# A change to a kernel

A Trainium2 kernel in raw Bass. Each change is traced through the code before it is run; then its result is given, and at the end why.

## The inputs

From the reference program:

~~~python
kernel_name = 'mk_recurrent_d1_jaxref_r2_63b9a3'
_drawn_inputs = setup_inputs
def setup_inputs(seed: int=0):
    np.random.seed(seed)
    _w = jnp.asarray
    def _L0_attn_setup():
        import jax, jax.numpy as jnp
        import numpy as np
        import math
        B, L, D, N = (8, 2048, 512, 16)
        key = jax.random.key(seed)
        k1, k2, k3, k4, k5, k6 = jax.random.split(key, 6)
        return {'x': jax.random.normal(k1, (B, L, D), dtype=jnp.float32), 'delta': jax.random.normal(k2, (D, N, 1), dtype=jnp.float32), 'alpha': jax.random.normal(k3, (D, N, 1), dtype=jnp.float32), 'beta': jax.random.normal(k4, (D, N, 1), dtype=jnp.float32), 'gamma': jax.random.normal(k5, (D, N), dtype=jnp.float32), 'omega': jax.random.normal(k6, (D,), dtype=jnp.float32)}
    _L0_attn_in = _L0_attn_setup()
    def _L0_ffn_setup():
        import jax, jax.numpy as jnp
        import numpy as np
        D_MODEL = 512
        NUM_EXPERTS = 8
        TOP_K = 2
        key = jax.random.key(seed)
        ks = jax.random.split(key, 5)
        scale = 1.0 / np.sqrt(D_MODEL)
        x = jax.random.normal(ks[0], (4, 1024, D_MODEL), dtype=jnp.float32)
        We = jax.random.uniform(ks[1], (NUM_EXPERTS, D_MODEL, D_MODEL), jnp.float32, -scale, scale)
        be = jax.random.uniform(ks[2], (NUM_EXPERTS, D_MODEL), jnp.float32, -scale, scale)
        Wg = jax.random.uniform(ks[3], (NUM_EXPERTS, D_MODEL), jnp.float32, -scale, scale)
        bg = jax.random.uniform(ks[4], (NUM_EXPERTS,), jnp.float32, -scale, scale)
        return {'x': x, 'We': We, 'be': be, 'Wg': Wg, 'bg': bg}
    _L0_ffn_in = _L0_ffn_setup()
    _d = {'L0_attn_x': _L0_attn_in['x'], 'L0_attn_delta': _L0_attn_in['delta'], 'L0_attn_alpha': _L0_attn_in['alpha'], 'L0_attn_beta': _L0_attn_in['beta'], 'L0_attn_gamma': _L0_attn_in['gamma'], 'L0_attn_omega': _L0_attn_in['omega'], 'L0_ffn_We': _L0_ffn_in['We'], 'L0_ffn_be': _L0_ffn_in['be'], 'L0_ffn_Wg': _L0_ffn_in['Wg'], 'L0_ffn_bg': _L0_ffn_in['bg']}
    _x0 = _d['L0_attn_x']
    _d['L0_attn_x'] = jax.random.normal(jax.random.fold_in(jax.random.key(seed), 1), (2, 4096, 512), dtype=_x0.dtype)
    del _x0
    return _d
def setup_inputs(seed=0):
    import zlib
    import numpy as np
    out = dict(_drawn_inputs(seed))
    spreads = {}
    factors = {'L0_ffn_be': 4.592}
    for name, (base, spread) in spreads.items():
        noise = np.random.default_rng([zlib.crc32(name.encode()), seed]).standard_normal(out[name].shape)
        drawn = base * np.exp(spread * noise) if base else spread * noise
        out[name] = jnp.asarray(drawn.astype(out[name].dtype))
    for name, factor in factors.items():
        out[name] = (out[name] * factor).astype(out[name].dtype)
    return out
~~~

## The kernel

This version passes the check below. Parts that the changes do not touch are left out, as marked.

~~~python
import concourse.bass as bass
from concourse import mybir
from contextlib import ExitStack
P = 128
D = 512
NB = 2
NT = 64
TPB = NT // NB
NS = 16
GC = P // NS
NG = D // GC
NQ = 4
GPQ = NG // NQ
NE = 8
NPAIR = NE * (NE - 1) // 2
MIN_ROUNDS = NT // 4
MAX_ROUNDS = -(-((NT * P + NPAIR * (P - 1)) // P) // 4)
NX = 4 * MAX_ROUNDS + 4
TF = 8
XS = 1024.0
TAPS_AT = 5
EPS = 1e-5
C_ID, C_TRI, C_MASK, C_DESC, C_PAIR, C_DA, C_DB, C_ONE, C_E0, C_E1, C_IOTA = (
    0, 128, 256, 264, 272, 300, 328, 356, 357, 358, 359)
NCST = 360
def program(nc, x, delta, alpha, beta, gamma, omega, weT, be, wgT, bg, cst, tok, out):
    f32, i32, bf16, f16 = mybir.dt.float32, mybir.dt.int32, mybir.dt.bfloat16, mybir.dt.float16
    ALU, ACT, AX = mybir.AluOpType, mybir.ActivationFunctionType, mybir.AxisListType
    with ExitStack() as ctx:
        def sb(name, shape, dt=f32):
            return ctx.enter_context(nc.sbuf_tensor(name, shape, dt))
        def sem(name):
            return ctx.enter_context(nc.semaphore(name))
        kr = nc.dram_tensor("kr", [D, 2 * P], f32, kind="Internal").ap()
        s_dram = nc.dram_tensor("s_rows", [NT * P, D], f32, kind="Internal").ap()
        table = nc.dram_tensor("slot_table", [NX * P, TF], f32, kind="Internal").ap()
        x_rows = x.rearrange("b l d -> (b l) d")
        out_rows = out.rearrange("b l d -> (b l) d")
        XN = sb("XN", [P, NQ, NT, P])
        R = sb("R", [P, NG, P])
        Tb = sb("Tb", [P, 2, GC, P])
        Xg = sb("Xg", [P, 2, GC, NT])
        Rg = sb("Rg", [P, 4, P])
        V = sb("V", [P, 2, 2, P])
        rhs2 = sb("rhs2", [P, 2, GC, NT])
        SC = sb("SC", [P, 2, NB, TPB + 1])
        maskcq = sb("maskcq", [P, NG, GC])
        C = sb("C", [P, NCST])
        tri16 = sb("tri16", [P, P], bf16)
        ones16 = sb("ones16", [P, P], bf16)
        wg = sb("wg", [P, NQ, NE])
        bgs = sb("bgs", [P, NE])
        om8 = sb("om8", [GC, NG])
        wmax = sb("wmax", [P, 4 * NE])
        scl = sb("scl", [P, 4])
        small = sb("small", [P, 14, NG])
        PW, SG, QP = small[:, 0:4], small[:, 4:6], small[:, 6:14]
        SLF = small[:, 12]
        ra = small[:, 0:8]
        pr28 = small[:, 8:12].rearrange("p a b -> p (a b)")[:, 0:8 * NPAIR].rearrange("p (a r) -> p a r", r=NPAIR)
        RT = sb("RT", [P, NPAIR * NT])
        CNT = sb("CNT", [P, NPAIR, NT], bf16)
        RB = sb("RB", [P, 1344])
        TOK = sb("TOK", [P, NT, TF])
        SLOT = sb("SLOT", [P, NT], i32)
        AB = sb("AB", [P, 2])
        EO = sb("EO", [1, P], i32)
# ... lines 68 to 71 left out
        carrier = sb("carrier", [1, 1])
        xnb = [m[:, u].rearrange("p a b -> p (a b)") for u in range(2) for m in (rhs2, Xg)]
        xnT = [RT[:, u * D:(u + 1) * D] for u in range(2)]
        cmask = RT[:, 2 * D:3 * D].rearrange("p (g d) -> p g d", d=GC)
        LG = RT[:, 0:D].rearrange("p (t e) -> p t e", e=NE)
        LQ = RT[:, D:2 * D].rearrange("p (t e) -> p t e", e=NE)
        LR = RT[:, 2 * D:3 * D].rearrange("p (t e) -> p t e", e=NE)
        SCAN = RT[:, :].rearrange("p (r t) -> p r t", t=NT)
        tab0 = CNT[:, :, :].rearrange("p r t -> p (r t)")[:, 0:2 * NX * TF].bitcast(f32)
        kS = [RB[0:GC, u * D:(u + 1) * D].rearrange("p (g j) -> p g j", g=4) for u in range(2)]
        cmg = RT[:, 3 * D:3 * D + 8 * GC].rearrange("p (u g d) -> p u g d", u=2, d=GC)
        OH = RB[:, 0:NPAIR * NT // 2].bitcast(bf16).rearrange("p (t r) -> p t r", r=NPAIR)
        TMP = RB[:, NPAIR * NT // 2:NPAIR * NT // 2 + NPAIR * 16].rearrange("p (t r) -> p t r", r=NPAIR)
# ... lines 85 to 92 left out
        def lanes(memory, *counts):
            at = [memory[:, i * D:(i + 1) * D] for i in range(sum(counts))]
            return [at[sum(counts[:k]):sum(counts[:k + 1])] for k in range(len(counts))]
        early = XN[:, 2].rearrange("p t d -> p (t d)")
        BE = early[:, 0:NE * D].rearrange("p (e h) -> p e h", e=NE)
        xg, xm, xmT = lanes(early[:, NE * D:], 4, 2, 2)
        xmT = [m.bitcast(f16).rearrange("p (f k) -> p f k", f=2) for m in xmT]
        sg, og = lanes(R[:, NG // 2:].rearrange("p g j -> p (g j)"), 4, 4)
        wch = [Rg[:, :, :].rearrange("p k j -> p (k j)"), CNTf[:, 0:D]]
        stage = R[:, 0:NQ * D // P].rearrange("p g j -> p (g j)").rearrange("p (c h) -> p c h", c=NQ)
        spread = RT[:, 3 * D + 64:3 * D + 64 + P]
        ba, bb = lanes(Tb[:, :, :, :].rearrange("p u c j -> p (u c j)"), 2, 2)
        tt, = lanes(Xg[:, :, :, :].rearrange("p u c t -> p (u c t)"), 2)
        gg, = lanes(rhs2[:, :, :, :].rearrange("p u c t -> p (u c t)"), 2)
        TB = RT[:, 0:NX * TF].rearrange("p (i f) -> p i f", f=TF)
        bank = [ctx.enter_context(nc.psum_tensor(f"bank{i}", [P, D], f32)) for i in range(8)]
        pLG = bank[6][:, :].rearrange("p (t e) -> p t e", e=NE)
        s_const, s_be, s_tab = sem("s_const"), sem("s_be"), sem("s_tab")
        sc_zero = sem("sc_zero")
        tk_ready = sem("tk_ready")
        kz_out = sem("kz_out")
        lg_ev, lg_done = sem("lg_ev"), sem("lg_done")
        w_in, w_free = [sem("w_in0"), sem("w_in1")], sem("w_free")
        wm_ready, wm_done, scl_ready = sem("wm_ready"), sem("wm_done"), sem("scl_ready")
        hi_ready, lo_ready, xhi_ready, xlo_ready = sem("hi_ready"), sem("lo_ready"), sem("xhi_ready"), sem("xlo_ready")
        st_in = [sem("st_in0"), sem("st_in1")]
        s_sig = sem("s_sig")
        z_ready = sem("z_ready")
# ... lines 121 to 127 left out
        t_in = [sem("t_in0"), sem("t_in1")]
        t_done, s2_done, o_ev = sem("t_done"), sem("s2_done"), sem("o_ev")
        s_out = [sem(f"s_out{q}") for q in range(NQ)]
        lg_read, m_ready, e_ready, oh_ready = sem("lg_read"), sem("m_ready"), sem("e_ready"), sem("oh_ready")
# ... lines 132 to 138 left out
        t_ready, g_ready, o_ready = sem("t_ready"), sem("g_ready"), sem("o_ready")
        block = ctx.enter_context(nc.Block())
        def col(c, n=1):
            return C[:, c:c + n]
        def need(eng, semaphore, value):
            if not isinstance(value, int) or value > 0:
                eng.wait_ge(semaphore, value)
        def experts_of(eng, n):
            both = eng.value_load(EO[0:1, bass.ds(n, 1)], min_val=0, max_val=NE * NE - 1)
            return both // NE, both % NE
        def each_round(eng, body):
            last = eng.value_load(last_round[0:1, 0:1], min_val=MIN_ROUNDS - 1, max_val=MAX_ROUNDS - 1)
            looped(eng, 0, MIN_ROUNDS, body)
            with eng.Fori(MIN_ROUNDS, MAX_ROUNDS) as i:
                with eng.If(i <= last):
                    body(i)
            return last
        def looped(eng, lo, hi, body, peel=1):
            for i in range(lo, lo + peel):
                body(i)
            if hi > lo + peel:
                with eng.Fori(lo + peel, hi) as i:
                    body(i)
        @block.sync
        def _(sp):
            x_tiles = x_rows.rearrange("(t p) (q d) -> p t q d", p=P, q=NQ)
            def tiles(i):
                for k in range(4):
                    need(sp, x_in[k], i * 16)
                    sp.dma_start(XN[:, :, bass.ds(i * 4 + k, 1), :].rearrange("p q o d -> p q (o d)"),
                                 x_tiles[:, bass.ds(i * 4 + k, 1)].rearrange("p o q d -> p (o q) d")
                                 ).then_inc(x_in[k], 16)
            tiles(0)
            sp.dma_start(C[:], cst).then_inc(s_const, 16)
            for k, a in enumerate((delta, alpha, beta, gamma)):
                sp.dma_start(PW[:, k, :], a).then_inc(s_const, 16)
            sp.dma_start(om8[:], omega).then_inc(s_const, 16)
            sp.dma_start(wg[:], wgT).then_inc(s_const, 16)
# ... lines 177 to 185 left out
            def chunks(i):
                for u in range(2):
                    need(sp, w_free, i * 2 + (u - 1))
                    sp.dma_start(wch[u].rearrange("p (o h) -> p o h", o=1), we_rows[:, bass.ds(i * 2 + u, 1), :]
                                 ).then_inc(w_in[u], 16)
            def load(i):
                tiles(i)
                chunks(i - 1)
# ... lines 194 to 199 left out
            def blocks(i):
                for r in range(2):
                    g = i * 2 + r
                    need(sp, t_done, g - 1)
                    sp.dma_start(Tb[:, r], kr_t[:, bass.ds(g * GC, GC), :]).then_inc(t_in[r], 16)
            s_view = s_dram.rearrange("(t p) d -> p t d", p=P)
            def store_s(q, j):
                sp.wait_ge(o_ev, GPQ * (q + 1))
                sp.dma_start(s_view[:, bass.ds(j * 8, 8), q * P:(q + 1) * P], XN[:, q, bass.ds(j * 8, 8), :]
                             ).then_inc(s_out[q], 16)
            looped(sp, 0, 8, blocks)
            def half_expert(e, r):
                need(sp, lo_ready, e * 4 + (2 * r - 2))
                sp.dma_start(stage[:, 2 * r:2 * r + 2], weT[:, 2 * r:2 * r + 2, bass.ds(e, 1), :]
                             .rearrange("p c o h -> p c (o h)")).then_inc(st_in[r], 16)
            def quarter(q, m, stored):
                for r in range(2):
                    blocks(m * 2 + (GPQ // 2 * q + r))
                    if q > 1 and not (isinstance(m, int) and q == 3 and m == 3 and r == 1):
                        half_expert(m + (4 * (q - 2) + r), 1 - r)
                    for j in stored[r]:
                        store_s(q - 1, j)
# ... lines 222 to 235 left out
        def _(pool):
            G_ = nc.gpsimd
            G_.memset(V[:], 0.0)
            G_.memset(tab0, 0.0)
            pool.drain()
            G_.memset(tab0.rearrange("p (i f) -> p i f", f=TF)[:, :, 0:2].bitcast(i32), NT * P).then_inc(z_ready, 1)
            G_.memset(R[:, :, P - 1:P], 1.0)
            pool.wait_ge(s_const, 16 * 9)
            pool.wait_ge(s_sig, 1)
            G_.tensor_copy(tri16[:], col(C_TRI, P))
            G_.tensor_tensor(PW[:, 0], SG[:, 0], SG[:, 1], ALU.mult)
            G_.tensor_tensor(PW[:, 1], SG[:, 0], PW[:, 2], ALU.mult)
            G_.tensor_scalar(PW[:, 3], PW[:, 3], NS ** -0.5, None, ALU.mult)
            pool.drain()
            G_.tensor_scalar(QP[:, 0], PW[:, 0], -1.0, 1.0, ALU.mult, ALU.add)
            G_.tensor_tensor(PW[:, 2], PW[:, 3], PW[:, 1], ALU.mult)
            pool.drain()
            G_.tensor_tensor(PW[:, 3], PW[:, 2], QP[:, 0], ALU.mult)
            for k in range(7):
                w = 1 << k
                G_.tensor_tensor(R[:, :, P - 2 * w:P - w], R[:, :, P - w:P],
                                 QP[:, k].unsqueeze(2).to_broadcast([P, NG, w]), ALU.mult)
                G_.tensor_tensor(QP[:, k + 1], QP[:, k], QP[:, k], ALU.mult)
                pool.drain()
            mask = col(C_MASK, GC).unsqueeze(1).to_broadcast([P, NG, GC])
            G_.tensor_tensor(cmask, mask, PW[:, 2].unsqueeze(2).to_broadcast([P, NG, GC]), ALU.mult)
            G_.tensor_tensor(maskcq[:], mask, PW[:, 3].unsqueeze(2).to_broadcast([P, NG, GC]), ALU.mult)
            pool.drain()
            def cm(u, j):
                G_.tensor_copy(cmg[:, u], cmask[:, bass.ds(j * 4, 4), :]).then_inc(cm_ready, 1)
            cm(0, 0)
            cm(1, 1)
            kr_g = kr.rearrange("(g d) j -> d g j", d=GC)
            def taps(i, last):
                for u in range(2):
                    pool.wait_ge(ks_ev, i * 2 + (u + 1))
                    G_.tensor_tensor(kS[u][:, :, P - 1:P], kS[u][:, :, P - 1:P],
                                     om8[:, bass.ds(i * 8 + 4 * u, 4)].unsqueeze(2), ALU.add).then_inc(ks_om, 1)
                    pool.wait_ge(ks_om, i * 2 + (u + 1))
                    G_.dma_start(kr_g[:, bass.ds(i * 8 + 4 * u, 4), 0:P], kS[u]).then_inc(ks_out[u], 16)
                    if not last:
                        cm(u, i * 2 + (2 + u))
            with pool.Fori(0, 7) as i:
                taps(i, False)
            taps(7, True)
            G_.memset(SC[:], 0.0)
            G_.memset(ones16[:], 1.0).then_inc(sc_zero, 1)
            def then_dma():
                nc.gpsimd.tensor_tensor(carrier[:], C[0:1, 0:1], C[0:1, 0:1], ALU.add)
            def scatter(i):
                for k in range(8):
                    t = i * 8 + k
                    nc.gpsimd.tensor_copy(pay[:, k].bitcast(i32), TOK[:, bass.ds(t, 1), :].rearrange("p o f -> p (o f)").bitcast(i32))
                    nc.gpsimd.tensor_copy(six[:, k:k + 1], SLOT[:, bass.ds(t, 1)]).then_inc(pay_ready, 1)
                    pool.wait_ge(pay_ready, t + 1)
                    then_dma()
                    nc.gpsimd.indirect_dma_start(
                        out=table, out_offset=bass.IndirectOffsetOnAxis(ap=six[:, k:k + 1], axis=0),
                        in_=pay[:, k], in_offset=None).then_inc(sc_done, 16)
# ... lines 295 to 300 left out
            for b in range(4):
                G_.memset(xg[b], 0.0)
            pool.wait_ge(rg_ready, NG)
            for b in range(4):
                last = G_.memset(sg[b], 0.0)
# ... lines 306 to 308 left out
            def gather_x(b, n):
                nc.gpsimd.tensor_copy(gix[:, b], TB[:, bass.ds(n, 1), 0:2].bitcast(i32).rearrange("p o f -> p (o f)")
                                      ).then_inc(g_ix, 1)
                pool.wait_ge(g_ix, n + 2)
                then_dma()
                nc.gpsimd.indirect_dma_start(
                    out=xg[b], out_offset=None, in_=x_rows,
                    in_offset=bass.IndirectOffsetOnAxis(ap=gix[:, b, 0:1], axis=0),
                    bounds_check=NT * P - 1, oob_is_err=False).then_inc(gx[b], 16)
            def gather_s(b, n):
                nc.gpsimd.indirect_dma_start(
                    out=sg[b], out_offset=None, in_=s_dram,
                    in_offset=bass.IndirectOffsetOnAxis(ap=gix[:, b, 1:2], axis=0),
                    bounds_check=NT * P - 1, oob_is_err=False).then_inc(gs[b], 16)
            def give(b, n):
                nc.gpsimd.tensor_copy(oix[:, b:b + 1], TB[:, bass.ds(n, 1), 0:1].bitcast(i32).rearrange("p o f -> p (o f)")
                                      ).then_inc(o_ix, 1)
                pool.wait_ge(o_ix, n + 1)
                then_dma()
                nc.gpsimd.indirect_dma_start(
                    out=out_rows, out_offset=bass.IndirectOffsetOnAxis(ap=oix[:, b:b + 1], axis=0),
                    in_=og[b], in_offset=None,
                    bounds_check=NT * P - 1, oob_is_err=False).then_inc(o_out[b], 16)
            for n in range(4):
                gather_x(n, n)
# ... lines 334 to 337 left out
            def steps(i):
                for k in range(4):
                    n = i * 4 + k
                    if isinstance(n, int) and n == 0:
                        continue
                    pool.wait_ge(o_ready, n)
                    gather_x((k + 3) % 4, n + 3)
                    give((k + 3) % 4, n - 1)
                    gather_s((k + 3) % 4, n + 3)
# ... lines 347 to 355 left out
        def _(act):
            act.wait_ge(s_const, 16 * 9)
            nc.scalar.activation(SG, PW[:, 0:2], ACT.Sigmoid).then_inc(s_sig, 1)
            def taps(j, u, i):
                act.wait_ge(pk_done, j + 1)
                need(act, ks_out[u], i * 16)
                nc.scalar.activation(kS[u], bank[2 + u][0:GC, :].rearrange("p (g j) -> p g j", g=4),
                                     ACT.Copy).then_inc(ks_ev, 1)
            def root(i):
                act.wait_ge(st_ready, i + 1)
                nc.scalar.activation(sd[:], ve[:], ACT.Sqrt).then_inc(sd_ready, 1)
            def turned(t, b):
                act.wait_ge(xT_done, t + 1)
                need(act, gate_done, t - 1)
                nc.scalar.activation(xnT[b], bank[b][:, :], ACT.Copy).then_inc(xT_ev, 1)
            def logits(n, u):
                act.wait_ge(gate_done, n * 2 + 2)
                need(act, lg_done, n - 1)
                nc.scalar.activation(lgS[u], bank[4 + u][0:NE, 0:2 * P], ACT.Copy).then_inc(lg_ev, 1)
            def norm(i, with_taps=False):
                act.wait_ge(tk_ready, i + 1)
                for k in range(4):
# ... lines 378 to 393 left out
            looped(act, 0, TAPS_AT, norm)
            looped(act, TAPS_AT, TAPS_AT + 8, lambda i: norm(i, True))
            looped(act, TAPS_AT + 8, NT // 4 - 1, norm, peel=0)
            norm(NT // 4 - 1)
# ... lines 398 to 401 left out
            def v_out(b, g):
                act.wait_ge(vt_done, g + 1)
                need(act, s1_done, g - 1)
                for o in range(2):
                    nc.scalar.activation(V[:, b, o].rearrange("p (h r) -> p h r", r=2 * NS)[:, :, o * NS:(o + 1) * NS],
                                         bank[b][:, 0:P].rearrange("p (h r) -> p h r", r=2 * NS)[:, :, o * NS:(o + 1) * NS],
                                         ACT.Copy).then_inc(v_ev, 1)
            def group_of(g):
                return XN[:, bass.ds(g // GPQ, 1), :, bass.ds(g % GPQ * GC, GC)].rearrange("p o t d -> p (o t) d")
            def power_copy(b, g):
                need(act, s2_done, g - 3)
                nc.scalar.activation(Rg[:, b], R[:, bass.ds(g, 1), :].rearrange("p o j -> p (o j)"), ACT.Copy
                                     ).then_inc(rg_ready, 1)
            def x_copy(b, g):
                need(act, t_done, g - 1)
                nc.scalar.activation(Xg[:, b], group_of(g).rearrange("p t d -> p d t"), ACT.Copy).then_inc(xg_ready, 1)
            def s_back(b, g):
                act.wait_ge(xn_placed, NT)
                act.wait_ge(s2_done, g + 1)
                nc.scalar.activation(group_of(g), bank[4 + b][:, :].rearrange("p (d t) -> p t d", d=GC),
                                     ACT.Copy).then_inc(o_ev, 1)
            act.wait_ge(w_free, 4 * NE)
            for g in range(3):
                power_copy(g, g)
            act.wait_ge(xT_done, NT)
            for g in range(2):
                x_copy(g, g)
            v_out(0, 0)
            def high_part(e, c):
                act.wait_ge(st_in[c // 2], e * 16 + 16)
                nc.scalar.activation(W16[:, bass.ds(e, 1), 0, c].rearrange("p o h -> p (o h)"), stage[:, c],
                                     ACT.Copy, scale=scl[:, 2:3]).then_inc(hi_ready, 1)
            def conv(i, split=False):
                for k in range(4):
                    g = i * 4 + k
                    if split:
                        high_part(i - NG // 8, k)
                    left = NG - 1 - g if isinstance(g, int) else NG
                    if left >= 1:
                        v_out((k + 1) % 2, g + 1)
                    if left >= 3:
                        power_copy((k + 3) % 4, g + 3)
                    if left >= 2:
                        x_copy(k % 2, g + 2)
                    s_back(k % 2, g)
            conv(0)
            act.wait_ge(m_ready, 1)
            nc.scalar.activation(ra[:, 4, :], ra[:, 3, :], ACT.Exp).then_inc(e_ready, 1)
            looped(act, 1, NG // 8, conv, peel=0)
            act.wait_ge(scl_ready, 1)
            for q in (0, 1):
                act.wait_ge(s_out[q], 16 * 8)
                looped(act, NG // 8 + 4 * q, NG // 8 + 4 * q + (4 if q == 0 else 3), lambda i: conv(i, True), peel=0)
            conv(NG // 4 - 1, True)
            act.wait_ge(s_tab, 32)
            act.wait_ge(o_ev, NG)
            def norm3(b, n, i):
                act.wait_ge(gx[b], i * 16 + 16)
                need(act, x3_done, n - 1)
                nc.scalar.activation(xm[b % 2], xg[b], ACT.Identity, bias=TB[:, bass.ds(n, 1), 4],
                                     scale=TB[:, bass.ds(n, 1), 5]).then_inc(xm_ready, 1)
            def high_x(b, n):
                act.wait_ge(x3_done, n + 1)
                need(act, mm_done, n - 1)
                nc.scalar.activation(xmT[b][:, 0], bank[b][:, :], ACT.Copy, scale=XS).then_inc(xhi_ready, 1)
            def biases(b, n):
                experts = experts_of(act, n)
                need(act, t_half, n - 1)
                for f, e, to in zip((2, 3), experts, (ba[b], bb[b])):
                    last = nc.scalar.activation(to, BE[:, bass.ds(e, 1), :].rearrange("p o h -> p (o h)"), ACT.Copy,
                                                scale=TB[:, bass.ds(n, 1), f])
                last.then_inc(b_ready, 1)
            def silu(b, n):
                act.wait_ge(t_ready, n + 1)
                need(act, o_ready, n - 1)
                nc.scalar.activation(gg[b], tt[b], ACT.Silu).then_inc(g_ready, 1)
            norm3(0, 0, 0)
# ... lines 479 to 481 left out
            def steps(i):
                for k in range(4):
                    n = i * 4 + k
                    high_x((k + 1) % 2, n + 1)
                    biases(k % 2, n)
                    if not (isinstance(n, int) and n == 0):
                        silu((k + 1) % 2, n - 1)
                    norm3((k + 2) % 4, n + 2, i + (k + 2) // 4)
# ... lines 490 to 492 left out
        def _(v):
            V_ = nc.vector
            def stats(i):
                for k in range(4):
                    v.wait_ge(x_in[k], i * 16 + 16)
                    V_.bn_stats(bst[:, k], XN[:, :, bass.ds(i * 4 + k, 1), :].rearrange("p q o d -> p q (o d)"))
            def variance(i):
                v.drain()
                for k in range(4):
                    V_.bn_aggr(mv[:, k], bst[:, k])
                v.drain()
                V_.tensor_scalar(ve[:], mv[:, :, 1], EPS, None, ALU.add).then_inc(st_ready, 1)
# ... lines 505 to 518 left out
            def chunk_maxima(i):
                for u in range(2):
                    v.wait_ge(w_in[u], i * 16 + 16)
                    V_.tensor_reduce(wmax[:, bass.ds(i * 2 + u, 1)], wch[u], AX.X, ALU.max,
                                     apply_absolute_value=True).then_inc(w_free, 1)
            def place(i):
                for k in range(4):
                    t = i * 4 + k
                    tile = XN[:, :, bass.ds(t, 1), :].rearrange("p q o d -> p q (o d)")
                    v.wait_ge(xn_norm, t + 1)
                    V_.tensor_scalar(tile, tile, TOK[:, bass.ds(t, 1), 5], TOK[:, bass.ds(t, 1), 4],
                                     ALU.mult, ALU.add).then_inc(xn_placed, 1)
            def norm(i):
                last = isinstance(i, int) and i == NT // 4 - 1
                if not last:
                    stats(i + 1)
                invert(i)
                if not last:
                    variance(i + 1)
                chunk_maxima(i)
                if not isinstance(i, int) or i > 0:
                    place(i - 1)
            stats(0)
            variance(0)
            v.wait_ge(s_const, 16 * 9)
            looped(v, 0, NT // 4 - 1, norm)
            norm(NT // 4 - 1)
            place(NT // 4 - 1)
            v.wait_ge(xn_placed, NT)
            v.wait_ge(xT_done, NT)
            v.wait_ge(sc_zero, 1)
            v.drain()
            V_.tensor_reduce(scl[:, 0:1], wmax[:], AX.X, ALU.max)
            v.drain()
            V_.tensor_copy(spread, scl[:, 0:1].to_broadcast([P, P])).then_inc(wm_ready, 1)
            def carry(g, b):
                pS = bank[2 + b][:, 0:NT]
                v.wait_ge(s1_done, g + 1)
                for s in range(NB):
                    V_.tensor_tensor_scan(
                        SC[:, b, s, 1:TPB + 1], QP[:, 7, bass.ds(g, 1)].to_broadcast([P, TPB]),
                        pS[:, s * TPB:(s + 1) * TPB], 0.0, ALU.mult, ALU.add).then_inc(s_ext, 1)
                v.drain()
                need(v, s2_done, g - 1)
                V_.tensor_tensor(
                    rhs2[:, b].rearrange("p d (s t) -> p d s t", s=NB),
                    maskcq[:, bass.ds(g, 1), :].rearrange("p o d -> p (o d)").unsqueeze(2).unsqueeze(3)
                    .to_broadcast([P, GC, NB, TPB]),
                    SC[:, b, :, 0:TPB].unsqueeze(1).to_broadcast([P, GC, NB, TPB]), ALU.mult
                ).then_inc(rhs2_ready, 1)
            bc = lambda a, n: a.unsqueeze(2).to_broadcast([P, NT, n])
            desc = col(C_DESC, NE).unsqueeze(1).to_broadcast([P, NT, NE])
            flat = lambda a: a.rearrange("p r t -> p (r t)")
            counts, scan = flat(CNT[:, :, :]), flat(SCAN)
            HALF = NPAIR * NT // 2
            def weight_scale():
                v.wait_ge(wm_done, 1)
                V_.tensor_reduce(scl[:, 0:1], bank[7][:, 0:P], AX.X, ALU.max)
                v.drain()
                V_.tensor_scalar(scl[:, 0:1], scl[:, 0:1], 2.0 ** -100, None, ALU.max)
                v.drain()
# ... lines 580 to 588 left out
            def low_part(e, c):
                v.wait_ge(hi_ready, e * 4 + (c + 1))
                V_.scalar_tensor_tensor(out=W16[:, bass.ds(e, 1), 1, c].rearrange("p o h -> p (o h)"),
                                        in0=stage[:, c], scalar=scl[:, 2:3],
                                        in1=W16[:, bass.ds(e, 1), 0, c].rearrange("p o h -> p (o h)"),
                                        op0=ALU.mult, op1=ALU.subtract).then_inc(lo_ready, 1)
            def logits():
                v.wait_ge(lg_done, NT // 2)
                V_.tensor_tensor(LG, pLG, bgs[:, :].unsqueeze(1).to_broadcast([P, NT, NE]), ALU.add)
                v.drain()
            def greatest(m):
                V_.tensor_reduce(ra[:, m], LG, AX.X, ALU.max)
                v.drain()
                V_.tensor_tensor(LQ, LG, bc(ra[:, m], NE), ALU.is_equal)
                v.drain()
            def lowest(r):
                V_.tensor_tensor(LQ, LQ, desc, ALU.mult)
                v.drain()
                V_.tensor_reduce(ra[:, r], LQ, AX.X, ALU.max)
                v.drain()
            def without(r):
                V_.tensor_tensor(LQ, desc, bc(ra[:, r], NE), ALU.is_equal)
                v.drain()
                V_.scalar_tensor_tensor(out=LG, in0=LQ, scalar=-3.0e38, in1=LG, op0=ALU.mult, op1=ALU.add)
                v.drain()
# ... lines 614 to 629 left out
            def one_hot(h):
                for u in range(2):
                    v.wait_ge(ks_out[u], 16 * 8)
                v.wait_ge(lg_done, NT // 2)
                t = slice(h * NT // 2, (h + 1) * NT // 2)
                V_.tensor_tensor(OH[:, t], col(C_PAIR, NPAIR).unsqueeze(1).to_broadcast([P, NT // 2, NPAIR]),
                                 ra[:, 6, t].unsqueeze(2).to_broadcast([P, NT // 2, NPAIR]), ALU.is_equal
                                 ).then_inc(oh_ready, 1)
            def weights():
                v.wait_ge(e_ready, 1)
                V_.tensor_scalar(ra[:, 0], ra[:, 4], 1.0, None, ALU.add)
                V_.tensor_scalar(ra[:, 1], ra[:, 2], -1.0, 1.0, ALU.mult, ALU.add)
                v.drain()
                V_.reciprocal(ra[:, 5], ra[:, 0])
                v.drain()
                V_.tensor_tensor(ra[:, 4], ra[:, 4], ra[:, 5], ALU.mult)
                v.drain()
            def weight(f):
                k1, k2 = ((2, 1), (1, 2))[f]
                V_.tensor_tensor(ra[:, 0], ra[:, 5], ra[:, k1], ALU.mult)
                V_.tensor_tensor(ra[:, 3], ra[:, 4], ra[:, k2], ALU.mult)
                v.drain()
                V_.tensor_tensor(TOK[:, :, 2 + f], ra[:, 0], ra[:, 3], ALU.add)
                v.drain()
                V_.tensor_scalar(TOK[:, :, 6 + f], TOK[:, :, 2 + f], scl[:, 1:2], None, ALU.mult)
            def count(c):
                v.wait_ge(cnt_done, c + 1)
                V_.tensor_copy(CNT[:, :, 16 * c:16 * c + 16],
                               bank[7 - c % 2][:, 0:16 * NPAIR].rearrange("p (t r) -> p r t", r=NPAIR)
                               ).then_inc(cnt_ev, 1)
                v.drain()
            def running(h):
                V_.tensor_tensor_scan(scan[:, h * HALF:(h + 1) * HALF], col(C_ONE).to_broadcast([P, HALF]),
                                      counts[:, h * HALF:(h + 1) * HALF],
                                      scan[:, HALF - 1:HALF] if h else 0.0, ALU.mult, ALU.add)
                v.drain()
            def before_tile():
                V_.tensor_tensor(scan, scan, counts, ALU.subtract)
                v.drain()
# ... lines 669 to 681 left out
            def starts():
                V_.tensor_tensor_scan(pr28[:, 2], col(C_ONE).to_broadcast([P, NPAIR]), pr28[:, 0], 0.0,
                                      ALU.mult, ALU.add)
                v.drain()
                V_.tensor_copy(last_round[:], pr28[:, 2, NPAIR - 1:NPAIR])
                V_.tensor_tensor(pr28[:, 3], pr28[:, 2], pr28[:, 0], ALU.subtract)
                v.drain()
                V_.tensor_tensor(pr28[:, 3].unsqueeze(2), pr28[:, 3].unsqueeze(2), SCAN[:, :, 0:1], ALU.subtract)
                V_.tensor_scalar(last_round[:], last_round[:], -1, None, ALU.add)
                v.drain()
                V_.tensor_scalar(last_round[:], last_round[:], 9, None, ALU.arith_shift_right)
                v.drain()
            def first_slot():
                V_.tensor_tensor(SCAN, SCAN, pr28[:, 3].unsqueeze(2).to_broadcast([P, NPAIR, NT]), ALU.add)
                v.drain()
# ... lines 697 to 709 left out
            def slot(c):
                v.wait_ge(pre_done, c + 1)
                V_.tensor_tensor(TMP, bank[7 - c % 2][:, 0:16 * NPAIR].rearrange("p (t r) -> p t r", r=NPAIR),
                                 SCAN[:, :, 16 * c:16 * c + 16].rearrange("p r t -> p t r"), ALU.add
                                 ).then_inc(pre_ev, 1)
                v.drain()
                V_.tensor_tensor(TMP, TMP, OH[:, 16 * c:16 * c + 16], ALU.mult)
                v.drain()
                V_.tensor_reduce(SLF[:, 16 * c:16 * c + 16], TMP, AX.X, ALU.add)
                v.drain()
# ... lines 720 to 734 left out
            def tile_experts():
                v.wait_ge(eo_done, 1)
                V_.tensor_copy(EO[:], bank[6][0:1, 0:P]).then_inc(eo_ready, 1)
            g = 0
            def then(*parts):
                nonlocal g
                carry(g, g % 2)
                g += 1
                for part, *args in parts:
                    part(*args)
# ... lines 745 to 772 left out
            v.wait_ge(s_tab, 32)
            v.wait_ge(o_ev, NG)
            def low_x(b, n):
                v.wait_ge(xhi_ready, n + 1)
                V_.scalar_tensor_tensor(out=xmT[b][:, 1], in0=bank[b][:, :], scalar=XS, in1=xmT[b][:, 0],
                                        op0=ALU.mult, op1=ALU.subtract).then_inc(xlo_ready, 1)
            def bias(b, n):
                v.wait_ge(b_ready, n + 1)
                V_.tensor_tensor(ba[b], ba[b], bb[b], ALU.add).then_inc(b_used, 1)
            def combine_a(b, n):
                v.wait_ge(b_used, n + 1)
                v.wait_ge(mm_done, n + 1)
                need(v, g_ready, n - 1)
                V_.scalar_tensor_tensor(out=tt[b], in0=bank[2 + b][:, :], scalar=TB[:, bass.ds(n, 1), 6], in1=ba[b],
                                        op0=ALU.mult, op1=ALU.add).then_inc(t_half, 1)
            def combine_b(b, n):
                v.wait_ge(t_half, n + 1)
                V_.scalar_tensor_tensor(out=tt[b], in0=bank[4 + b][:, :], scalar=TB[:, bass.ds(n, 1), 7], in1=tt[b],
                                        op0=ALU.mult, op1=ALU.add).then_inc(t_ready, 1)
            def final(b, n, i):
                v.wait_ge(gs[b], i * 16 + 16)
                v.wait_ge(g_ready, n + 1)
                V_.tensor_tensor(gg[b % 2], gg[b % 2], sg[b], ALU.mult)
                v.drain()
                need(v, o_out[b], i * 16)
                V_.tensor_tensor(og[b], gg[b % 2], xg[b], ALU.add).then_inc(o_ready, 1)
            low_x(0, 0)
            def steps(i):
                for k in range(4):
                    n = i * 4 + k
                    first = isinstance(n, int) and n == 0
                    if not first:
                        combine_a((k + 1) % 2, n - 1)
                    low_x((k + 1) % 2, n + 1)
                    if not first:
                        combine_b((k + 1) % 2, n - 1)
                    bias(k % 2, n)
                    if not first:
                        final((k + 3) % 4, n - 1, i if k > 0 else i - 1)
# ... lines 812 to 816 left out
        def _(pe):
            ident = col(C_ID, P)
            pe.wait_ge(s_const, 16 * 9)
            def taps(j, u):
                pe.wait_ge(cm_ready, j + 1)
                need(pe, ks_ev, j - 1)
                for k in range(4):
                    last = nc.tensor.matmul(bank[2 + u][0:GC, k * P:(k + 1) * P], cmg[:, u, k],
                                            R[:, bass.ds(j * 4 + k, 1), :].rearrange("p o j -> p (o j)"),
                                            start=True, stop=True)
                last.then_inc(pk_done, 1)
            def turn(t, b):
                pe.wait_ge(xn_norm, t + 1)
                need(pe, xT_ev, t - 1)
                for c in range(NQ):
                    last = nc.tensor.transpose(bank[b % 2][:, c * P:(c + 1) * P], xnb[b][:, c * P:(c + 1) * P], ident)
                last.then_inc(xT_done, 1)
            def gate(t, b, n, u, k):
                pe.wait_ge(xT_ev, t + 1)
                if k == 0:
                    need(pe, lg_ev, n - 1)
                for c in range(NQ):
                    last = nc.tensor.matmul(bank[4 + u][0:NE, k * P:(k + 1) * P], wg[:, c], xnT[b][:, c * P:(c + 1) * P],
                                            start=(c == 0), stop=(c == NQ - 1))
                last.then_inc(gate_done, 1)
            def gate_turn(n, u):
                pe.wait_ge(lg_ev, n + 1)
                for k in range(2):
                    last = nc.tensor.matmul(bank[6][:, bass.ds(n * 2 * NE + k * NE, NE)], lgS[u][:, k * P:(k + 1) * P],
                                            ident[0:NE, 0:NE], start=True, stop=True)
                last.then_inc(lg_done, 1)
            def norm(i, with_taps=False):
                first = isinstance(i, int) and i == 0
                for k in range(4):
                    turn(i * 4 + k, k)
                    if not (first and k == 0):
                        gate(i * 4 + (k - 1), (k - 1) % 2, i * 2 + (k + 1) // 2 - 1, (k + 1) // 2 % 2 ^ 1, (k - 1) % 2)
                    if k % 2 == 1 and not (first and k == 1):
                        gate_turn(i * 2 + (k // 2 - 1), 1 - k // 2)
                    if with_taps and k % 2 == 0:
                        taps(i * 2 + (k // 2 - 2 * TAPS_AT), k // 2)
            looped(pe, 0, TAPS_AT, norm)
            looped(pe, TAPS_AT, TAPS_AT + 8, lambda i: norm(i, True), peel=1)
            looped(pe, TAPS_AT + 8, NT // 4, norm, peel=0)
            gate(NT - 1, 1, NT // 2 - 1, 1, 1)
            gate_turn(NT // 2 - 1, 1)
            def v_turn(g, k):
                pe.wait_ge(rg_ready, g + 1)
                need(pe, v_ev, g * 2 - 2)
                nc.tensor.transpose(bank[k % 2][:, 0:P], Rg[:, k], ident).then_inc(vt_done, 1)
            def states(g, k):
                pe.wait_ge(xg_ready, g + 1)
                pe.wait_ge(v_ev, g * 2 + 2)
                need(pe, s_ext, g * 2 - 2)
                for h in range(4):
                    for o in range(2):
                        last = nc.tensor.matmul(bank[2 + k % 2][32 * h:32 * h + 32, 0:NT],
                                                V[:, k % 2, o, 32 * h:32 * h + 32], Xg[:, k % 2, 2 * h + o],
                                                start=(o == 0), stop=(o == 1))
                last.then_inc(s1_done, 1)
            def within(g, k, i):
                pe.wait_ge(t_in[k % 2], i * 32 + 16 * (k // 2 + 1))
                need(pe, o_ev, g - 1)
                for c in range(GC):
                    last = nc.tensor.matmul(bank[4 + k % 2][:, c * NT:(c + 1) * NT], Tb[:, k % 2, c], Xg[:, k % 2, c],
                                            start=(c == 0), stop=False)
                last.then_inc(t_done, 1)
            def before(g, k):
                pe.wait_ge(rhs2_ready, g + 1)
                nc.tensor.matmul(bank[4 + k % 2][:, :], Rg[:, k], rhs2[:, k % 2].rearrange("p d t -> p (d t)"),
                                 start=False, stop=True).then_inc(s2_done, 1)
            def conv(i):
                for k in range(4):
                    g = i * 4 + k
                    more = not (isinstance(g, int) and g == NG - 1)
                    if more:
                        v_turn(g + 1, (k + 1) % 4)
                    within(g, k, i)
                    if more:
                        states(g + 1, (k + 1) % 4)
                    before(g, k)
                    if isinstance(g, int):
                        after(g)
            oh = OH.rearrange("p t r -> p (t r)")
            def pairs(c, weights, done):
                nc.tensor.matmul(bank[7 - c % 2][:, 0:16 * NPAIR], weights[:],
                                 oh[:, c * 16 * NPAIR:(c + 1) * 16 * NPAIR], start=True, stop=True).then_inc(done, 1)
            def after(g):
                if g == 0:
                    pe.wait_ge(wm_ready, 1)
                    nc.tensor.matmul(bank[7][:, 0:P], spread, ident, start=True, stop=True).then_inc(wm_done, 1)
                for c in {5: (0, 1), 6: (2, 3)}.get(g, ()):
                    pe.wait_ge(oh_ready, 2)
                    need(pe, cnt_ev, c - 1)
                    pairs(c, ones16, cnt_done)
                for c in {10: (0, 1), 13: (2,), 14: (3,)}.get(g, ()):
                    pe.wait_ge(cnt_ev, 4)
                    need(pe, pre_ev, c - 1)
                    pairs(c, tri16, pre_done)
                if g == 19:
                    pe.wait_ge(ab_ready, 1)
                    pe.wait_ge(pre_ev, 4)
                    nc.tensor.matmul(bank[6][0:1, 0:P], AB[:, 0:1], ident, start=True, stop=True).then_inc(eo_done, 1)
            v_turn(0, 0)
            states(0, 0)
            for i in range(5):
                conv(i)
            looped(pe, 5, NG // 4 - 1, conv, peel=0)
            conv(NG // 4 - 1)
            def turn3(n, b):
                pe.wait_ge(xm_ready, n + 1)
                need(pe, xlo_ready, n - 1)
                for c in range(NQ):
                    last = nc.tensor.transpose(bank[b][:, c * P:(c + 1) * P], xm[b][:, c * P:(c + 1) * P], ident)
                last.then_inc(x3_done, 1)
            def products(n, b, ea, eb):
                pe.wait_ge(xlo_ready, n + 1)
                need(pe, t_ready, n - 1)
                for c in range(NQ):
                    for y, e in ((2, ea), (4, eb)):
# ... lines 937 to 948 left out
            def steps(i):
                for k in range(4):
                    n = i * 4 + k
                    ea, eb = experts_of(pe, n)
                    turn3(n + 1, (k + 1) % 2)
                    products(n, k % 2, ea, eb)
# ... lines 955 to 975 left out
def kernel(L0_attn_x, L0_attn_delta, L0_attn_alpha, L0_attn_beta, L0_attn_gamma, L0_attn_omega,
# ... lines 977 to 994 left out
    args = [nc.dram_tensor(f"in_{n}", a.shape, mybir.dt.from_np(a.dtype), kind="ExternalInput").ap()
            for n, a in arrays.items()]
    out = nc.dram_tensor("out", L0_attn_x.shape, mybir.dt.float32, kind="ExternalOutput").ap()
# ... lines 998 to 1001 left out
~~~

## The check

Each version is built for the chip and then run in the instruction-level simulator with its race detector on. The run must end, and the outputs must be finite and agree with the reference within bounds. A version can fail by a data race, a semaphore race, a deadlock, NaN or inf, wrong values, a read of memory that it has not written, or a refusal by the build. The simulator fills memory that was never written with NaN and refuses most reads of bytes that still belong to an earlier tile.

## Change 1, to the kernel above

~~~diff
--- before.py
+++ after.py
@@ -44,7 +44,7 @@
         V = sb("V", [P, 2, 2, P])
         rhs2 = sb("rhs2", [P, 2, GC, NT])
         SC = sb("SC", [P, 2, NB, TPB + 1])
-        maskcq = sb("maskcq", [P, NG, GC])
+        maskcq = sb("maskcq", [P, NG, 2])
         C = sb("C", [P, NCST])
         tri16 = sb("tri16", [P, P], bf16)
         ones16 = sb("ones16", [P, P], bf16)
@@ -105,7 +105,9 @@
         tt, = lanes(Xg[:, :, :, :].rearrange("p u c t -> p (u c t)"), 2)
         gg, = lanes(rhs2[:, :, :, :].rearrange("p u c t -> p (u c t)"), 2)
         TB = RT[:, 0:NX * TF].rearrange("p (i f) -> p i f", f=TF)
-        bank = [ctx.enter_context(nc.psum_tensor(f"bank{i}", [P, D], f32)) for i in range(8)]
+        psum = ctx.enter_context(nc.psum_tensor("psum", [P, 8, D], f32))
+        bank = [psum[:, i] for i in range(8)]
+        PO = [psum[:, 2:6, u * 2 * NT:(u + 1) * 2 * NT].rearrange("p h (o t) -> p h o t", o=2) for u in range(2)]
         pLG = bank[6][:, :].rearrange("p (t e) -> p t e", e=NE)
         s_const, s_be, s_tab = sem("s_const"), sem("s_be"), sem("s_tab")
         sc_zero = sem("sc_zero")
@@ -259,7 +261,8 @@
                 pool.drain()
             mask = col(C_MASK, GC).unsqueeze(1).to_broadcast([P, NG, GC])
             G_.tensor_tensor(cmask, mask, PW[:, 2].unsqueeze(2).to_broadcast([P, NG, GC]), ALU.mult)
-            G_.tensor_tensor(maskcq[:], mask, PW[:, 3].unsqueeze(2).to_broadcast([P, NG, GC]), ALU.mult)
+            G_.tensor_tensor(maskcq[:], col(C_E0, 2).unsqueeze(1).to_broadcast([P, NG, 2]),
+                             PW[:, 3].unsqueeze(2).to_broadcast([P, NG, 2]), ALU.mult)
             pool.drain()
             def cm(u, j):
                 G_.tensor_copy(cmg[:, u], cmask[:, bass.ds(j * 4, 4), :]).then_inc(cm_ready, 1)
@@ -418,8 +421,8 @@
             def s_back(b, g):
                 act.wait_ge(xn_placed, NT)
                 act.wait_ge(s2_done, g + 1)
-                nc.scalar.activation(group_of(g), bank[4 + b][:, :].rearrange("p (d t) -> p t d", d=GC),
-                                     ACT.Copy).then_inc(o_ev, 1)
+                nc.scalar.activation(group_of(g).rearrange("p t (h o) -> p t h o", h=4),
+                                     PO[b].rearrange("p h o t -> p t h o"), ACT.Copy).then_inc(o_ev, 1)
             act.wait_ge(w_free, 4 * NE)
             for g in range(3):
                 power_copy(g, g)
@@ -552,7 +555,7 @@
             v.drain()
             V_.tensor_copy(spread, scl[:, 0:1].to_broadcast([P, P])).then_inc(wm_ready, 1)
             def carry(g, b):
-                pS = bank[2 + b][:, 0:NT]
+                pS = bank[b][:, P:P + NT]
                 v.wait_ge(s1_done, g + 1)
                 for s in range(NB):
                     V_.tensor_tensor_scan(
@@ -561,10 +564,10 @@
                 v.drain()
                 need(v, s2_done, g - 1)
                 V_.tensor_tensor(
-                    rhs2[:, b].rearrange("p d (s t) -> p d s t", s=NB),
+                    rhs2[:, b, 0:2].rearrange("p d (s t) -> p d s t", s=NB),
                     maskcq[:, bass.ds(g, 1), :].rearrange("p o d -> p (o d)").unsqueeze(2).unsqueeze(3)
-                    .to_broadcast([P, GC, NB, TPB]),
-                    SC[:, b, :, 0:TPB].unsqueeze(1).to_broadcast([P, GC, NB, TPB]), ALU.mult
+                    .to_broadcast([P, 2, NB, TPB]),
+                    SC[:, b, :, 0:TPB].unsqueeze(1).to_broadcast([P, 2, NB, TPB]), ALU.mult
                 ).then_inc(rhs2_ready, 1)
             bc = lambda a, n: a.unsqueeze(2).to_broadcast([P, NT, n])
             desc = col(C_DESC, NE).unsqueeze(1).to_broadcast([P, NT, NE])
@@ -870,7 +873,7 @@
                 need(pe, s_ext, g * 2 - 2)
                 for h in range(4):
                     for o in range(2):
-                        last = nc.tensor.matmul(bank[2 + k % 2][32 * h:32 * h + 32, 0:NT],
+                        last = nc.tensor.matmul(bank[k % 2][32 * h:32 * h + 32, P:P + NT],
                                                 V[:, k % 2, o, 32 * h:32 * h + 32], Xg[:, k % 2, 2 * h + o],
                                                 start=(o == 0), stop=(o == 1))
                 last.then_inc(s1_done, 1)
@@ -878,13 +881,16 @@
                 pe.wait_ge(t_in[k % 2], i * 32 + 16 * (k // 2 + 1))
                 need(pe, o_ev, g - 1)
                 for c in range(GC):
-                    last = nc.tensor.matmul(bank[4 + k % 2][:, c * NT:(c + 1) * NT], Tb[:, k % 2, c], Xg[:, k % 2, c],
-                                            start=(c == 0), stop=False)
+                    last = nc.tensor.matmul(PO[k % 2][:, c // 2, c % 2], Tb[:, k % 2, c], Xg[:, k % 2, c],
+                                            start=(c % 2 == 0), stop=False)
                 last.then_inc(t_done, 1)
             def before(g, k):
                 pe.wait_ge(rhs2_ready, g + 1)
-                nc.tensor.matmul(bank[4 + k % 2][:, :], Rg[:, k], rhs2[:, k % 2].rearrange("p d t -> p (d t)"),
-                                 start=False, stop=True).then_inc(s2_done, 1)
+                for h in range(4):
+                    q = slice(32 * h, 32 * h + 32)
+                    last = nc.tensor.matmul(PO[k % 2][:, h].rearrange("p o t -> p (o t)"), Rg[q, k],
+                                            rhs2[q, k % 2, 0:2].rearrange("p d t -> p (d t)"), start=False, stop=True)
+                last.then_inc(s2_done, 1)
             def conv(i):
                 for k in range(4):
                     g = i * 4 + k
~~~

### Trace

1. The hunks, in order.
 - `maskcq` shrinks from `[P, NG, 8]` to `[P, NG, 2]`.
 - `bank0..7` become views of one PSUM tensor `psum`. New `PO[u]` covers banks 2 to 5, columns 0-127 (u=0) or 128-255 (u=1).
 - Pool fills `maskcq` from `C_E0`, `C_E1` (columns 357, 358).
 - `s_back` reads `PO[b]` instead of bank 4+b.
 - `carry` reads `bank[b][:, 128:192]` instead of bank 2+b, and writes only `rhs2[:, b, 0:2]`.
 - `states` writes bank k%2, columns 128-191.
 - `within` writes `PO[k % 2]`, with start on even c.
 - `before` becomes four K=32 matmuls, one increment on the last.

2. Shapes. Eight banks of 512 fp32 are 16 KiB per partition, so `psum` fills PSUM exactly as before. `psum[:, i]` is still `[P, 512]`. `PO[u]` is `[P, 4, 2, 64]`, steps 512, 64, 1. One `within` output is 64 columns in bank 2 + c//2; one `before` output is 128 adjacent columns in bank 2+h. No matmul crosses a bank.

3. Operands. `s_back` output is t64, h4, o2 with steps 128, 2, 1; its input has steps 1, 512, 64. Both have three free dims and equal counts, and dim 0 alone carries partitions. ScalarE may read PSUM. Output channel 2h+o matches c//2, c%2 of `within`. In `before`, `Rg[q, k]` and `rhs2[q, ...]` both start at partition 32h, giving the same row tile.

4. Does the algebra hold? `states` puts channel 2h+o at partitions 32h+16o..+15, because `v_out` fills V in 16-column halves of each 32 block. With a mask of halves, rhs2 column o in quadrant h keeps exactly channel 2h+o. That needs `C_E0` to be 1 on the first 16 of each 32 partitions and `C_E1` on the others. The constants are left out, so the point stays unsettled. `maskcq` is written after Pool's `s_const` wait, and its readers' chain is as before. The part `rhs2[:, b, 2:8]`, which `carry` no longer writes, has no reader in `before`.

5. Accumulation bits. For g=0, c=0 starts in bank 2 and clears that bank's bits on all four quadrants. c=1 has no start, finds columns 64-127 clear and overwrites. c=2 starts bank 3, and so on. `before(0)` then adds onto columns with bits set. Could `within(1)` clear bits that `before(0)` needs? PE order is `within(0)`, `states(1)`, `before(0)`, `v_turn(2)`, `within(1)`, and the PSUM page of the Trainium skill says PE writes land in issue order. The sum of g=0 is already complete, and a start clears bits, not data. `states(1)` goes to bank 1, outside 2 to 5. The bits are sound.

6. Row tiles in `before`. The four matmuls use different row tiles and may run together. They write banks 2, 3, 4, 5, one each, so no two row tiles meet in a bank. The single increment on the last is sound, since matmuls complete in program order.

7. Banks 0 and 1 now hold both V transposes and states. Does `v_turn(2)` write bank 0 while VectorE scans `bank[0][:, 128:192]` for g=0? `v_turn(2)` follows `before(0)`, whose `pe.wait_ge(rhs2_ready, g + 1)` needs the carry multiply of g=0, which comes after its scans and drain. The scans are over. Does `v_out(1)` meet `states(1)` in bank 1? `pe.wait_ge(v_ev, g * 2 + 2)` with g=1 needs 4, so both ACT reads have ended. `v_out(2)` needs `vt_done` 3, again after `before(0)`. These pairs are ordered, as they are at middle g=17 and at g=31, which has no next group.

8. Entry into banks 2 to 5. ScalarE's tap reads of banks 2 and 3 precede the kr stores and so the Tb load behind `t_in`. Logit reads of banks 4 and 5 precede the `gate_turn` waits on `lg_ev`. At exit, VectorE waits `o_ev` NG before its expert work, and `norm3` follows the ACT wait of the same value; the first product needs `xlo_ready`, issued after that wait. Both edges hold.

9. Now `s_back` against the next `within`. Before the change g=0 used bank 4 and g=1 bank 5; now both use banks 2 to 5 over all partitions. Which wait separates `s_back(0)` from `within(1)`? `need(pe, o_ev, g - 1)` at g=1 asks for 0, so no wait is emitted. `s_back(0)` starts at `s2_done` 1, set by the last matmul of `before(0)`. PE goes straight to `v_turn(2)`, then `within(1)`.

10. Other waits that might order them: `v_turn(2)` needs `rg_ready` 3, given by the power copies ahead of the loop, and `v_ev` 2, given by `v_out(0)`. `within(1)` needs `t_in[1]` 16, a Tb load with no wait for `o_ev` ahead of it. `xg_ready` 2 was already given. ACT's step 0 is `v_out(1)`, `power_copy(3)`, `x_copy(2)`, `s_back(0)`, and none of PE's waits names the last. So ACT reads banks 2 to 5, columns 0-127, while PE writes the same banks, columns 128-255.

11. A middle trip, g=17: `within(18)` needs `o_ev` 17, met by `s_back(16)`, while `s_back(17)` gives 18. For the last pair, `within(31)` needs 30 and `s_back(30)` gives 31. The gap is there on every trip. The read covers 512 elements per lane, about 0.43 us at 1.2 GHz plus fixed cost; `within` begins one transpose after `before`, and its eight matmuls pass through banks 2 to 5. If Tb and Xg are ready, overlap is natural.

12. Do disjoint columns save it? The PSUM page of the Trainium skill says a TensorE write and a ScalarE read in one bank and quadrant at one time raise `PSUM_COLLISION`, disjoint columns included, and that guarding must be by bank and quadrant. All four quadrants are shared here. The wait distance of two groups suited alternating banks, and the new layout alternates columns only.

13. Weighing. The unordered bank sharing begins at g=0/g=1 and recurs at each group. Wrong values from the unseen `C_E0`, `C_E1` contents are possible, but would show only at the output comparison, later than a race report. Bits, operands, space and semaphore counts hold. The forecast is a PSUM bank conflict between `s_back(g)` on ScalarE and `within(g+1)` on TensorE.

Verdict before the run: it fails with a data race (chance of passing: 12 in 100).

### Result

The version failed with a data race.

~~~text
PsumBankConflict: PSUM bank conflict (core 0): Activation READ(psum) and the earlier PE WRITE(psum) both use PSUM bank 2, partitions 0-31, and nothing orders them: the earlier instruction is PE instruction #674 and engine Activation is only synchronized with PE instructions through #670.
Prior Instruction I-5082 :  PE Matmult out=[dt.float32@psum_set+1216:[[4096, 128], [1, 64]]] in=[dt.float32@Xg_set+576:[[1024, 128], [1, 64]], dt.float32@Tb_set+1152:[[2048, 128], [1, 128]]] start_tensor_calc=False stop_tensor_calc=False tile_size=(128, 128) tile_position=(0, 0) 
Current Instruction I-1787 : ACT Activation wait:S[s2_done]>=1 out=[dt.float32@XN_set:[[32768, 128], [128, 64], [1, 8]]] in=[dt.float32@psum_set+1024:[[4096, 128], [1, 64], [512, 4], [64, 2]], 0, 1, 0] func=ActivationFunctionType.Copy  update:S[o_ev]++1
~~~

## Trying a fix

Steps 9 to 11 found this fault: the ACT read waiting on `s2_done` >= 1 is `s_back(0)`, and PE #674 is a matmul of `within(1)`. `need(pe, o_ev, g - 1)` in `within` is one group short; it has to ask for `g`.

~~~diff
--- before.py
+++ after.py
@@ -880,5 +880,5 @@
             def within(g, k, i):
                 pe.wait_ge(t_in[k % 2], i * 32 + 16 * (k // 2 + 1))
-                need(pe, o_ev, g - 1)
+                need(pe, o_ev, g)
                 for c in range(GC):
                     last = nc.tensor.matmul(PO[k % 2][:, c // 2, c % 2], Tb[:, k % 2, c], Xg[:, k % 2, c],
~~~

`within(g)` now waits for `s_back(g - 1)`, so reads and writes of banks 2 to 5 take turns. A deadlock is unlikely: that read needs `before(g - 1)` and `v_turn(g)`, both earlier on PE, and `states(g + 1)` already waits for `v_out(g + 1)`, which ACT issues after the same read. The step of `s_back(g)` increments `o_ev` only after this wait. The remaining risk is the unseen contents of `C_E0` and `C_E1`, which could give wrong values. Chance of passing: 88 in 100.

The patched version passed the check.

The run confirms the order and bears out the values from the `C_E0` and `C_E1` masks, within the check's bounds; it was not run on a chip. The patch cures the fault. It gives up the overlap of `within(g)` with `s_back(g - 1)`, so alternating the columns of `PO` no longer separates two groups in flight. No other printed place needs mending, and the change's other hunks were not tested alone.

## Why change 1 failed

The deciding rule is in the PSUM page of the Trainium skill: different engines are kept apart by bank and quadrant, disjoint columns included. Before the change `bank[4 + k % 2]` gave neighbouring groups different banks, so a wait two groups deep was enough. By that page an actual overlap on a chip raises `PSUM_COLLISION` and mostly corrupts the read. Whether these two accesses overlap in time there was not run.

The trace in hindsight. The forecast was right. Step 9 decided it by evaluating the wait at g=1 as 0. Step 10 excluded the waits it listed, and step 12 applied the bank and quadrant rule to disjoint columns.

Steps 7 and 11 take g=31 for the last group, which is false. GC is 128 // 16 = 8, so NG is 512 // 8 = 64 and the last group is g=63. The last pair is `s_back(62)` and `within(63)`: the old wait asks for 62, and `s_back(62)` gives 63. The gap of one is the same there, so the conclusion stands.

One detail of step 9 is also false: PE does not go straight to `v_turn(2)`. `conv` calls `after(0)` first, which waits for `wm_ready` 1 and issues a matmul into bank 7, and step 10 does not list that wait. VectorE gives `wm_ready` before its first `carry`, so before `s_back(0)` can start, and the wait orders nothing against that read.

Step 4 left the contents of `C_E0` and `C_E1` open because the constants are not printed. The patched version keeps that mask and passes the value check, so the doubt did not turn into a fault. The overlap in step 11 is a timing estimate and was not run.

To carry over. When a PSUM output that alternated between banks is re-laid so that consecutive groups share banks and alternate only columns, recount the wait for the reading engine's release. Where the groups share quadrants of those banks too, that wait or another must cover the immediately preceding group, because PSUM ordering goes by bank and quadrant.
